# A change to a kernel

A Trainium2 kernel in raw Bass. Each change is traced through the code before it is run; then its result is given, and at the end why.

## The inputs

From the reference program:

~~~python
kernel_name = 'mk_vit_tower_d1_tok_img768_r4_3ce28e'
~~~

The reference program's inputs, by name, type and shape:

~~~text
x: float32 [64, 3, 64, 64]
L0_tok_gamma: float32 [3840]
L0_tok_beta: float32 [3840]
L0_tok_W: float32 [3840, 192]
L0_tok_b: float32 [192]
L0_attn_W_qkv: float32 [192, 576]
L0_attn_b_qkv: float32 [576]
L0_attn_W_proj: float32 [192, 192]
L0_attn_b_proj: float32 [192]
L0_attn_W_gp: float32 [192, 49]
L0_attn_alpha: float32 []
L0_ffn_v_w: float32 [192]
L0_ffn_v_b: float32 []
L0_ffn_gate_w: float32 [192, 8]
L0_ffn_gate_b: float32 [8]
L0_ffn_w1: float32 [8, 192, 768]
L0_ffn_b1: float32 [8, 768]
L0_ffn_w2: float32 [8, 768, 192]
L0_ffn_b2: float32 [8, 192]
L0_ffn_out_w: float32 [2, 192]
L0_ffn_out_b: float32 [192]
L0_ffn_bk_scale: float32 [192]
~~~

## The kernel

This version passes the check below. Parts that the changes do not touch are left out, as marked.

~~~python
from contextlib import ExitStack
import concourse.bass as bass
from concourse import mybir
F32 = mybir.dt.float32
F32R = mybir.dt.float32r
BF16 = mybir.dt.bfloat16
I32 = mybir.dt.int32
U32 = mybir.dt.uint32
ACT = mybir.ActivationFunctionType
ALU = mybir.AluOpType
AX = mybir.AxisListType
P = 128
IMAGES, PLACES, D = 64, 16, 192
TOKENS = IMAGES * PLACES
TILES = TOKENS // P
HALF = TILES // 2
RING = 4
SPLIT = 2
HT = HALF * P
LO = 128
HI = D - LO
SHIFTS = 5
FEATURES = 3840
CHUNKS = 8
INNER = 6
EDGE = 96
CROWS = [P] * INNER + [EDGE] * 2
GROUPS = 49
VG = D + GROUPS
E, F = 8, 768
FC = F // P
FH = F // 2
TOP = 2
BLOCKS = (TOP * TOKENS - E) // P + E
BCOLS = BLOCKS + 1
FAR = 2 * TOP * TOKENS
RAW = 2
BR = 96
EPS = 1e-5
SCALE = float(D) ** -0.5
C_ID, C_DIAG, C_TRI, C_ONE = 0, 128, 256, 384
C_MULT = 512
C_EXP = C_MULT + CHUNKS
C_THR = C_EXP + E
C_RESET = C_THR + E
C_BLK = C_RESET + E * TILES
C_BLK128 = C_BLK + BCOLS
C_TILE = C_BLK128 + BCOLS
C_PART = C_TILE + TOP * TILES
C_OFF = C_PART + 1
C_ALL = C_OFF + P
def tower(nc, pixels, mult_w, edge_w, gammas_betas, tok_b, wqkv, wpg, b_proj, alpha, gate, w1, bias1, w2, b2, spec_w, bk,
          consts, out):
    hn2_rows = nc.dram_tensor("hn2_rows", (TOKENS, D), F32, kind="Internal").ap()
    y_rows = nc.dram_tensor("y_rows", (TOP * TOKENS, D), F32, kind="Internal").ap()
    with ExitStack() as ctx:
        def sb(name, shape, dt=F32):
            return ctx.enter_context(nc.sbuf_tensor(name, shape, dt))
        def sem(name):
            return ctx.enter_context(nc.semaphore(name))
        bank = [ctx.enter_context(nc.psum_tensor(f"bank{i}", [P, 512], F32)) for i in range(5, 8)]
        psT = ctx.enter_context(nc.psum_tensor("psT", [P, 4, 512], F32))
        psE = ctx.enter_context(nc.psum_tensor("psE", [P, 512], F32))
        b0, b1, b2k, b3 = (psT[:, i, :] for i in range(4))
        b4 = psE[:, :]
        b5, b6, b7 = (t[:, :] for t in bank)
        cst = sb("cst", [P, C_ALL])
        sizes = [2 * TOKENS, TOKENS, 2 * D, CHUNKS * (D + 1), SHIFTS * D, SHIFTS * D, TILES * D, D]
        with nc.sbuf_tensor("X", [P, CHUNKS, TOKENS], F32) as X, nc.sbuf_tensor("early", [P, sum(sizes)], F32) as early:
# ... lines 70 to 72 left out
        raw = shared[:, 0:RAW * F].rearrange("p (a f) -> p a f", a=RAW)
        w1bh = sb("w1bh", [P, E, F], F32R)
        w1ah = sb("w1ah", [P, E, F], F32R)
# ... lines 76 to 80 left out
        part = [early[:, starts[i]:starts[i + 1]] for i in range(len(sizes))]
# ... lines 82 to 122 left out
        hT = qk[:, 1, 0:F].rearrange("p (c n) -> p c n", n=P)
# ... lines 124 to 138 left out
        vT = sb("vT", [TILES, P])
        lg = sb("lg", [P, TILES, E])
        gate_st = sb("gate_st", [P, 3, TILES])
        pr = sb("pr", [P, TILES, E])
        m8 = sb("m8", [P, TILES, 8])
        i8 = sb("i8", [P, TILES, 8], U32)
        cw = sb("cw", [P, TOP, TILES])
        idxf = sb("idxf", [P, TOP, TILES])
        oh = sb("oh", [P, TOP, TILES, E])
        ohp = sb("ohp", [P, TOP, TILES, E])
        M = sb("M", [P, TILES, E])
# ... lines 150 to 154 left out
        slots = sb("slots", [P, 3, TOP * TILES])
        sloti = sb("sloti", [P, 2, TOP * TILES], I32)
        gidr = sb("gidr", [P, BCOLS], I32)
        offb = sb("offb", [P, P], BF16)
        offs = sb("offs", [P, TOP * TILES], BF16)
        JH, JB = TOP * TILES * P // 2, TOP * TILES * BCOLS
        ohoff = shared[:, 0:JH].bitcast(BF16).rearrange("p (r n) -> p r n", n=P)
        ohblk = shared[:, JH:JH + JB].rearrange("p (r n) -> p r n", n=BCOLS)
        tabr = shared[:, JH + JB:JH + 2 * JB].bitcast(BF16).rearrange("p (r a n) -> p r a n", a=2, n=BCOLS)
        tab = sb("tab", [P, 5, BCOLS])
        gid = sb("gid", [P, BCOLS], I32)
        sid = sb("sid", [P, BCOLS], I32)
        cur = sb("cur", [P, 2], I32)
# ... lines 168 to 170 left out
        nblk = sb("nblk", [1, 2], I32)
# ... lines 172 to 179 left out
        add = sb("add", [P, PLACES, 2])
        ch = sb("ch", [P, PLACES, 2])
        chj = sb("chj", [P, PLACES, 2])
        chd = sb("chd", [P, 2, PLACES])
        back = sb("back", [IMAGES, PLACES, 2])
        z = sb("z", [IMAGES, 2, PLACES])
        zz = sb("zz", [IMAGES, 4, PLACES])
        xg = sb("xg", [P, D])
        xah = sb("xah", [P, P], F32R)
        xal = sb("xal", [P, P], F32R)
        xbb = sb("xbb", [P, P], F32R)
        xbh = sb("xbh", [P, P], F32R)
        ysb = sb("ysb", [P, D])
# ... lines 193 to 196 left out
        ident = cst[:, C_ID:C_ID + P]
        diag = cst[:, C_DIAG:C_DIAG + P]
        ones = cst[:, C_ONE:C_ONE + P]
        half = [slice(0, HALF), slice(HALF, TILES)]
        cols = [slice(0, HT), slice(HT, TOKENS)]
        names = """s_cst s_gb s_tokb s_qkv s_wp s_bpr s_alpha s_gate s_b2 s_sw d_b1 d_bias s_w2 s_bk
            v_weff a_sq v_chain p_chain p_prod p_acc pe_w t_sum t_bias v_bias v_h p_hb pe_hT a_hT pe_qk av_qk a_q v_qk pe_vg a_vp a_gelu
            v_gsub a_gexp v_gw pe_gwT a_gwT pe_wvT a_wvT pe_wg a_wg
            pe_s pe_gw v_csub a_cexp v_A pe_AT a_AT pe_o v_h1 d_hn2 pe_h2T v_hT pe_gate v_v pe_vT a_vT d_v
            v_lsub a_lexp v_M pe_rank v_tabr pe_tab v_tab v_emap p_ones a_sig v_sig v_comb pe_combT v_feat d_feat v_sw
            a_combT d_gather pe_xT a_xh pe_up0 pe_up1 a_ge pe_hgT v_hgT pe_y v_y d_scatter pe_base v_base
            d_yb0 d_yb1 d_yb2 d_yb3 v_out d_out p_gidx p_sidx p_pass p_col v_sq p_done p_hi p_lo p_b1 v_xl v_cmul a_Aw a_hn v_nmr v_offs p_off v_hnb a_off v_var a_sd""".split()
        S = {n: sem(n) for n in dict.fromkeys(names)}
        d_x = [sem(f"d_x{c}") for c in range(CHUNKS)]
        d_raw = [sem(f"d_raw{i}") for i in range(RAW)]
# ... lines 212 to 214 left out
        def _(sp):
            sp.dma_start(cst[:, :], consts).then_inc(S["s_cst"], 16)
            sp.dma_start(gb[:, :, :, :], gammas_betas).then_inc(S["s_gb"], 16)
            for c in range(CHUNKS):
# ... lines 219 to 255 left out
            def second_weights(e):
                sp.dma_start(w2s[:, e * FC:(e + 1) * FC, :],
                             w2[e].rearrange("(c p) d -> p c d", p=P)).then_inc(S["s_w2"], 16)
# ... lines 259 to 285 left out
        def _(pool):
# ... lines 287 to 318 left out
            pool.tensor_tensor(colsum, weff[:, 0, 0:D], weff[:, 1, 0:D], ALU.add).then_inc(S["p_col"], 1)
# ... lines 320 to 322 left out
                pool.tensor_tensor(colsum[0:k], colsum[0:k], weff[0:k, c, 0:D], ALU.add).then_inc(S["p_col"], 1)
# ... lines 324 to 331 left out
            pool.tensor_copy(b1h[:, :], b1r[:, :]).then_inc(S["p_b1"], 1)
            pool.wait_ge(S["p_b1"], 1)
            pool.tensor_tensor(b1l[:, :], b1r[:, :], b1h[:, :].bitcast(F32), ALU.subtract).then_inc(S["p_b1"], 1)
# ... lines 335 to 339 left out
            for c in range(2 * E):
                e = c % E
                if c > 0:
                    pool.wait_ge(S["p_lo"], c)
                pool.wait_ge(d_raw[c % RAW], 32 * (c // RAW + 1))
                hi = (w1ah if c < E else w1bh)[:, e, :]
                pool.tensor_copy(hi, raw[:, c % RAW, :]).then_inc(S["p_hi"], 1)
                pool.wait_ge(S["p_hi"], c + 1)
                k = P if c < E else HI
                pool.tensor_tensor((w1al if c < E else w1bl)[0:k, e, :], raw[0:k, c % RAW, :],
                                   hi[0:k].bitcast(F32), ALU.subtract).then_inc(S["p_lo"], 1)
            pool.wait_ge(S["pe_o"], 2)
            pool.wait_ge(S["p_lo"], 2 * E)
            pool.memset(feat[:, :], 1.0).then_inc(S["p_ones"], 1)
            pool.wait_ge(S["v_tab"], 1)
            pool.wait_ge(S["v_emap"], 1)
            pool.wait_ge(S["d_hn2"], 32)
            m = pool.value_load(nblk[0:1, 1:2], min_val=TOP * TOKENS // P - 2, max_val=BLOCKS - 2)
            last_row = pool.to_reg(TOP * TOKENS - 1)
            def gather(b):
                pool.tensor_copy(cur[:, 0:1], gid[:, bass.ds(b, 1)]).then_inc(S["p_gidx"], 1)
                pool.wait_ge(S["p_gidx"], b + 1)
                pool.sem_inc(S["p_pass"], 1)
                pool.indirect_dma_start(xg[:, :], None, hn2_rows,
                                        bass.IndirectOffsetOnAxis(cur[:, 0:1], 0)
                                        ).then_inc(S["d_gather"], 16)
            def scatter(b):
                pool.wait_ge(S["v_y"], b + 1)
                pool.sem_inc(S["p_pass"], 1)
                pool.tensor_copy(cur[:, 1:2], sid[:, bass.ds(b, 1)]).then_inc(S["p_sidx"], 1)
                pool.wait_ge(S["p_sidx"], b + 1)
                pool.sem_inc(S["p_pass"], 1)
                pool.indirect_dma_start(y_rows, bass.IndirectOffsetOnAxis(cur[:, 1:2], 0), ysb[:, :], None,
                                        bounds_check=last_row, oob_is_err=False
                                        ).then_inc(S["d_scatter"], 16)
            gather(0)
            for b in range(1, 3):
                pool.wait_ge(S["pe_xT"], b)
                gather(b)
            with pool.Fori(0, m) as i:
                pool.wait_ge(S["pe_xT"], i + 3)
                pool.sem_inc(S["p_pass"], 1)
                gather(i + 3)
                scatter(i)
            scatter(m)
            scatter(m + 1)
            pool.wait_ge(S["d_scatter"], m * 16 + 32)
            pool.sem_inc(S["p_done"], 1)
        @block.scalar
        def _(act):
# ... lines 390 to 395 left out
            act.wait_ge(S["v_var"], 1)
            act.activation(st[:, 6, :], st[:, 5, :], ACT.Sqrt).then_inc(S["a_sd"], 1)
            def deviation(f, turn):
                act.wait_ge(S["v_var"], turn)
                act.activation(sd[:, half[f]], var[:, half[f]], ACT.Sqrt).then_inc(S["a_sd"], 1)
            def norm_rows(src, f):
                for t in range(f * HALF + SPLIT, (f + 1) * HALF):
                    act.activation(hn[:, t, :], src[:, t, :], ACT.Identity, bias=nmr[:, t:t + 1],
                                   scale=rstd[:, t:t + 1]).then_inc(S["a_hn"], 1)
            act.wait_ge(S["pe_wvT"], 1)
            act.activation(wvTa[:, :], b7[:, 0:D + 1], ACT.Copy).then_inc(S["a_wvT"], 1)
            act.activation(wvTb[:, :], b7[0:HI, 256:256 + D + 1], ACT.Copy).then_inc(S["a_wvT"], 1)
            act.wait_ge(S["pe_wg"], 1)
            act.activation(wga[:, :], b7[:, 0:VG], ACT.Copy).then_inc(S["a_wg"], 1)
            act.activation(wgb[:, :], b7[0:HI + 1, 256:256 + VG], ACT.Copy).then_inc(S["a_wg"], 1)
            for f in range(2):
                deviation(f, f + 2)
                act.wait_ge(S["v_nmr"], f + 1)
                norm_rows(h, f)
            for f in range(2):
                act.wait_ge(S["pe_hT"], f + 1)
                act.activation(hnTa[:, cols[f]], (b7, b4)[f], ACT.Copy).then_inc(S["a_hT"], 1)
            for f in range(2):
                act.wait_ge(S["pe_qk"], 3 * f + 1)
                act.activation(q0[:, cols[f]], b0, ACT.Copy).then_inc(S["a_q"], 1)
                act.wait_ge(S["pe_qk"], 3 * f + 2)
                act.activation(k0[:, cols[f]], b1, ACT.Copy).then_inc(S["a_q"], 1)
                act.wait_ge(S["pe_vg"], f + 1)
                act.activation(gw[:, half[f], :].rearrange("p (a b) g -> p a b g", b=2), vg[:, :, :, D:VG],
                               ACT.Gelu).then_inc(S["a_gelu"], 1)
                act.activation(vp[:, half[f], :].rearrange("p (a b) g -> p a b g", b=2), vg[:, :, :, 0:D],
                               ACT.Copy).then_inc(S["a_vp"], 1)
            act.wait_ge(S["s_alpha"], 16)
            act.activation(sig[:, 1:2], sig[:, 0:1], ACT.Exp, scale=-1.0).then_inc(S["a_sig"], 1)
            for f in range(2):
                act.wait_ge(S["v_gsub"], f + 1)
                act.activation(gw[:, half[f], :], gw[:, half[f], :], ACT.Exp).then_inc(S["a_gexp"], 1)
            for f in range(2):
                act.wait_ge(S["pe_gwT"], f + 1)
                act.activation(gwT[:, cols[f]], (b0, b1)[f][0:GROUPS, :], ACT.Copy).then_inc(S["a_gwT"], 1)
            for f in range(2):
                act.wait_ge(S["v_csub"], f + 1)
                act.activation(ct[:, half[f], :], ct[:, half[f], :], ACT.Exp).then_inc(S["a_cexp"], 1)
            for f in range(2):
                act.wait_ge(S["pe_AT"], f + 1)
                act.activation(AT[:, half[f], :].rearrange("p t n -> p (t n)"), (b0, b1)[f],
                               ACT.Copy).then_inc(S["a_AT"], 1)
            for f in range(2):
                deviation(f, f + 4)
                act.wait_ge(S["v_nmr"], f + 3)
                norm_rows(hb, f)
            for f in range(2):
                act.wait_ge(S["pe_h2T"], f + 1)
                act.activation(hnTa[:, cols[f]], (b7, b4)[f], ACT.Copy).then_inc(S["a_hT"], 1)
            act.wait_ge(S["v_lsub"], 1)
            act.activation(pr[:, :, :], lg[:, :, :], ACT.Exp).then_inc(S["a_lexp"], 1)
            act.wait_ge(S["pe_vT"], 1)
            act.activation(vT[:, :], b4[0:TILES, 0:P], ACT.Copy).then_inc(S["a_vT"], 1)
            for f in range(2):
                act.wait_ge(S["pe_combT"], f + 1)
                act.activation(combT[:, cols[f]], (b5, b6)[f][0:E, :], ACT.Copy).then_inc(S["a_combT"], 1)
            act.wait_ge(S["v_emap"], 1)
            n = act.value_load(nblk[0:1, 0:1], min_val=TOP * TOKENS // P, max_val=BLOCKS)
            def high_x(b):
                act.activation(xah[:, :], b7[:, 0:P], ACT.Copy).then_inc(S["a_xh"], 1)
                act.activation(xbb[0:HI, :], b7[0:HI, P:2 * P], ACT.Copy).then_inc(S["a_xh"], 1)
                act.wait_ge(S["a_xh"], b * 3 + 2)
                act.activation(xbh[0:HI, :], xbb[0:HI, :].bitcast(F32), ACT.Copy).then_inc(S["a_xh"], 1)
            def gelu(part):
                act.activation(hg[:, part * FH:(part + 1) * FH], (b0, b1)[part][:, 0:FH],
                               ACT.Gelu_apprx_tanh).then_inc(S["a_ge"], 1)
# ... lines 467 to 484 left out
        def _(dve):
            count = [0]
            def link(ins):
                count[0] += 1
                ins.then_inc(S["v_chain"], 1)
                dve.wait_ge(S["v_chain"], count[0])
# ... lines 491 to 494 left out
            def sum_squares(c):
                k = CROWS[c]
                dve.wait_ge(S["a_sq"], c + 1)
                mult = cst[0:k, C_MULT + c:C_MULT + c + 1]
                if c == 0:
                    ins = dve.tensor_scalar(sqsum[:, :], Xsq[:, 0, :], mult, None, ALU.mult)
                else:
                    dve.wait_ge(S["v_sq"], c)
                    ins = dve.scalar_tensor_tensor(sqsum[0:k], Xsq[0:k, c % 2, :], mult, sqsum[0:k], ALU.mult, ALU.add)
                ins.then_inc(S["v_sq"], 1)
# ... lines 505 to 531 left out
            dve.tensor_scalar(st[:, 5, :], st[:, 2, :], EPS, None, ALU.add).then_inc(S["v_var"], 1)
# ... lines 533 to 555 left out
                dve.tensor_scalar(var[:, half[f]], mv[:, half[f], 1], EPS, None, ALU.add).then_inc(S["v_var"], 1)
# ... lines 557 to 560 left out
                dve.sem_inc(S["v_nmr"], 1)
# ... lines 562 to 631 left out
            gv = psT[:, 2:4, 0:HALF * 16].rearrange("p f (t n) -> p f t n", n=16)
            by = lambda a: a.rearrange("p (f t) -> p f t", f=2)
            dve.tensor_scalar(by(vcl[:, :]), gv[:, :, :, E], -3.0, 3.0, ALU.max, ALU.min).then_inc(S["v_v"], 1)
            link(dve.tensor_reduce(by(gate_st[:, 0, :]), gv[:, :, :, 0:E], AX.X, ALU.max))
            dve.tensor_tensor(lg[:, :, :].rearrange("p (f t) e -> p f t e", f=2), gv[:, :, :, 0:E],
                              by(gate_st[:, 0, :]).unsqueeze(3).broadcast_to([P, 2, HALF, E]),
                              ALU.subtract).then_inc(S["v_lsub"], 1)
            dve.wait_ge(S["a_lexp"], 1)
            link(dve.tensor_reduce(gate_st[:, 1, :], pr[:, :, :], AX.X, ALU.add))
            link(dve.reciprocal(gate_st[:, 2, :], gate_st[:, 1, :]))
            link(dve.tensor_tensor(pr[:, :, :], pr[:, :, :],
                                   gate_st[:, 2, :].unsqueeze(2).broadcast_to([P, TILES, E]), ALU.mult))
            for t in range(TILES):
                ins = dve.max(m8[:, t, :], pr[:, t, :])
            link(ins)
            for t in range(TILES):
                ins = dve.max_index(i8[:, t, :], m8[:, t, :], pr[:, t, :])
            link(ins)
            link(dve.tensor_copy(idxf[:, :, :], i8[:, :, 0:TOP].rearrange("p t j -> p j t")))
            link(dve.tensor_tensor(oh[:, :, :, :].rearrange("p j t e -> p (j t) e"),
                                   idxf[:, :, :].rearrange("p j t -> p (j t)").unsqueeze(2).broadcast_to(
                                       [P, TOP * TILES, E]),
                                   cst[:, C_EXP:C_EXP + E].unsqueeze(1).broadcast_to([P, TOP * TILES, E]),
                                   ALU.is_equal))
            dve.tensor_tensor(M[:, :, :], oh[:, 0], oh[:, 1], ALU.add).then_inc(S["v_M"], 1)
            link(dve.tensor_tensor(gate_st[:, 0, :], m8[:, :, 0], m8[:, :, 1], ALU.add))
            link(dve.reciprocal(gate_st[:, 1, :], gate_st[:, 0, :]))
            link(dve.tensor_tensor(cw[:, :, :], m8[:, :, 0:TOP].rearrange("p t j -> p j t"),
                                   gate_st[:, 1, :].unsqueeze(1).broadcast_to([P, TOP, TILES]), ALU.mult))
            dve.wait_ge(S["pe_rank"], 1)
            tot = b3[:, 0:E * TILES]
            pre = b3[:, 256:256 + E * TILES]
            fl = lambda a: a.rearrange("p e t -> p (e t)")
            link(dve.tensor_tensor_scan(fl(incl[:, :, :]), cst[:, C_RESET:C_RESET + E * TILES], tot, 0.0,
                                        ALU.mult, ALU.add))
# ... lines 667 to 679 left out
            link(dve.tensor_copy(sloti[:, 0, :], slots[:, 0, :]))
            link(dve.tensor_scalar(sloti[:, 1, :], sloti[:, 0, :], P - 1, None, ALU.bitwise_and))
            link(dve.tensor_copy(slots[:, 1, :], sloti[:, 1, :]))
            dve.tensor_copy(offs[:, :], slots[:, 1, :])
            link(dve.tensor_tensor(slots[:, 2, :], slots[:, 0, :], slots[:, 1, :], ALU.subtract))
            dve.wait_ge(S["p_lo"], 2 * E)
            JT = TOP * TILES
            dve.tensor_tensor(ohoff[:, :, :], offs[:, :].unsqueeze(2).broadcast_to([P, JT, P]),
                              offb[:, :].unsqueeze(1).broadcast_to([P, JT, P]), ALU.is_equal)
            link(dve.tensor_tensor(ohblk[:, :, :], slots[:, 2, :].unsqueeze(2).broadcast_to([P, JT, BCOLS]),
                                   cst[:, C_BLK128:C_BLK128 + BCOLS].unsqueeze(1).broadcast_to([P, JT, BCOLS]),
                                   ALU.is_equal))
            dve.tensor_scalar(tabr[:, :, 0, :], ohblk[:, :, :], cst[:, C_PART:C_PART + 1], None, ALU.mult)
            dve.tensor_tensor(tabr[:, :, 1, :], ohblk[:, :, :],
                              cst[:, C_TILE:C_TILE + JT].unsqueeze(2).broadcast_to([P, JT, BCOLS]),
                              ALU.mult).then_inc(S["v_tabr"], 1)
# ... lines 696 to 705 left out
            dve.scalar_tensor_tensor(sid[:, :], tab[:, 2, :], -1.0, tab[:, 3, :], ALU.add, ALU.add)
            link(dve.tensor_scalar(gidr[:, :], tab[:, 2, :], -1.0, 0.0, ALU.add, ALU.max))
            dve.tensor_scalar(gid[:, :], gidr[:, :], TOKENS - 1, None, ALU.bitwise_and).then_inc(S["v_tab"], 1)
            for j in range(TOP):
                ins = dve.tensor_tensor(combt[:, j], oh[:, j], cw[:, j, :].unsqueeze(2).broadcast_to([P, TILES, E]),
                                        ALU.mult)
            link(ins)
# ... lines 713 to 719 left out
            dve.tensor_scalar(a4[:, :, 1, 0], v4[:, :, 1], -1.0, None, ALU.mult)
            link(dve.memset(add[:, :, 1], -1.0))
            link(dve.tensor_copy(ch[:, 0, :], add[:, 0, :]))
            for n in range(1, PLACES):
                link(dve.tensor_tensor_reduce(chj[:, n, :], ch[:, n - 1, :], ch[:, n - 1, :], 1.0, 0.0, ALU.mult,
                                              ALU.add, chd[:, 0, n:n + 1]))
                link(dve.reciprocal(chd[:, 1, n:n + 1], chd[:, 0, n:n + 1]))
                link(dve.scalar_tensor_tensor(ch[:, n, :], ch[:, n - 1, :], chd[:, 1, n:n + 1], add[:, n, :],
                                              ALU.mult, ALU.add))
            c4 = ch[:, :, :].rearrange("p (a b) c -> p a b c", b=2)
            link(dve.tensor_scalar(c4[:, :, 1, 0], c4[:, :, 1, 0], -1.0, None, ALU.mult))
            link(dve.tensor_copy(back[:, :, :], ch[IMAGES:P, ::-1, :]))
# ... lines 732 to 739 left out
            link(dve.scalar_tensor_tensor(z[:, 1, :], zz[:, 1, :], -1.0, zz[:, 3, :], ALU.mult, ALU.mult))
            link(dve.tensor_scalar(z[:, :, :], z[:, :, :], -10.0, 10.0, ALU.max, ALU.min))
            dve.sem_inc(S["v_feat"], 1)
            m = dve.value_load(nblk[0:1, 1:2], min_val=TOP * TOKENS // P - 2, max_val=BLOCKS - 2)
            def low_x(b):
                dve.wait_ge(S["a_xh"], b * 3 + 2)
                dve.tensor_tensor(xal[:, :], b7[:, 0:P], xah[:, :].bitcast(F32), ALU.subtract)
                dve.tensor_tensor(xbb[HI:P, :], b7[0:HI, P:2 * P], xbb[0:HI, :].bitcast(F32),
                                  ALU.subtract).then_inc(S["v_xl"], 1)
            def take_h(b):
                for part in range(2):
                    dve.wait_ge(S["pe_hgT"], b * 2 + part + 1)
                    dve.tensor_copy(hT[:, 3 * part:3 * part + 3, :].rearrange("p c n -> p (c n)"),
                                    (b2k, b3)[part][:, 0:FH]).then_inc(S["v_hgT"], 1)
            def take_y(b):
                dve.wait_ge(S["pe_y"], b + 1)
                dve.tensor_copy(ysb[:, :], b4[:, 0:D]).then_inc(S["v_y"], 1)
            low_x(0)
            low_x(1)
            take_h(0)
            low_x(2)
            take_y(0)
            with dve.Fori(0, m) as i:
                take_h(i + 1)
                low_x(i + 3)
                dve.wait_ge(S["d_scatter"], i * 16 + 16)
                take_y(i + 1)
            take_h(m + 1)
            dve.wait_ge(S["d_scatter"], m * 16 + 16)
            take_y(m + 1)
            for t in range(TILES):
# ... lines 771 to 785 left out
        def _(pe):
            tview = psT[:, :, :].rearrange("p a (b n) -> p a b n", b=2)
            def tok(t):
                return slice(t * P, (t + 1) * P)
# ... lines 790 to 806 left out
            V = 2 * D
# ... lines 808 to 830 left out
            for f in range(2):
# ... lines 832 to 845 left out
                for t in range(HALF):
                    dst = vg[:, t // 2, t % 2, 0:VG]
                    T = f * HALF + t
# ... lines 849 to 851 left out
            for f in range(2):
                pe.wait_ge(S["a_q"], 2 * f + 2)
                pe.wait_ge(S["v_qk"], f + 1)
                for t in range(HALF):
                    T = f * HALF + t
# ... lines 857 to 866 left out
            for f in range(2):
                pe.wait_ge(S["a_gwT"], f + 1)
                for t in range(HALF):
                    T = f * HALF + t
                    mm = pe.matmul((b6, b5)[f][:, tok(t)], gwT[:, tok(T)], gwT[:, tok(T)], start=True, stop=True)
                mm.then_inc(S["pe_gw"], 1)
            for f in range(2):
# ... lines 874 to 879 left out
                for t in range(HALF):
                    T = f * HALF + t
# ... lines 882 to 885 left out
            for f in range(2):
                pe.wait_ge(S["v_hnb"], f + 3)
                pe.wait_ge(S["a_hn"], (f + 3) * (HALF - SPLIT))
                for t in range(HALF):
                    pe.transpose((b7, b4)[f][:, tok(t)], hn[:, f * HALF + t, 0:LO], ident)
                for t in range(HALF):
                    mm = pe.transpose((b0, b1)[f][0:HI, tok(t)], hn[:, f * HALF + t, LO:D], ident)
                mm.then_inc(S["pe_h2T"], 1)
                pe.wait_ge(S["a_hT"], f + 3)
                pe.wait_ge(S["v_hT"], f + 3)
                for t in range(HALF):
                    T = f * HALF + t
# ... lines 898 to 902 left out
            pe.wait_ge(S["v_v"], 1)
            pe.transpose(b4[0:TILES, 0:P], vcl[:, :], ident).then_inc(S["pe_vT"], 1)
            pe.wait_ge(S["v_M"], 1)
            mo = M[:, :, :].rearrange("p t e -> p e t")
            pe.matmul(b3[:, 0:E * TILES], ones, mo, start=True, stop=True)
            pe.matmul(b3[:, 256:256 + E * TILES], cst[:, C_TRI:C_TRI + P], mo, start=True,
                      stop=True).then_inc(S["pe_rank"], 1)
            pe.wait_ge(S["v_tabr"], 1)
            JT = TOP * TILES
            for r in range(JT):
                mm = pe.matmul(b2k[:, 0:2 * BCOLS], ohoff[:, r, :], tabr[:, r, :, :].rearrange("p a b -> p (a b)"),
                               start=(r == 0), stop=(r == JT - 1))
# ... lines 915 to 925 left out
            def expert(b):
                return pe.value_load(emap[0:1, bass.ds(b, 1)], min_val=0, max_val=E - 1)
            first = expert(0)
            last_expert = pe.alloc_register("last_expert")
            pe.reg_mov(last_expert, first)
            def turn_x():
                pe.transpose(b7[:, 0:P], xg[:, 0:LO], ident)
                pe.transpose(b7[0:HI, P:2 * P], xg[:, LO:D], ident).then_inc(S["pe_xT"], 1)
            def up(part, e, b):
                dst = (b0, b1)[part][:, 0:FH]
                fs = slice(part * FH, (part + 1) * FH)
                pe.matmul(dst, xah[:, :], w1ah[:, bass.ds(e, 1), fs], start=True, stop=False)
                pe.matmul(dst, xah[:, :], w1al[:, bass.ds(e, 1), fs], start=False, stop=False)
                pe.matmul(dst, xbh[0:HI + 2, :], w1bl[:, bass.ds(e, 1), fs], start=False, stop=False)
                if part == 0:
                    pe.wait_ge(S["v_xl"], b + 1)
                pe.matmul(dst, xal[:, :], w1ah[:, bass.ds(e, 1), fs], start=False, stop=False)
                pe.matmul(dst, xbb[:, :], w1bh[:, bass.ds(e, 1), fs], start=False,
                          stop=True).then_inc(S[f"pe_up{part}"], 1)
            def turn_h():
                for c in range(FC):
                    part = c // 3
                    mm = pe.transpose((b2k, b3)[part][:, (c % 3) * P:(c % 3 + 1) * P], hg[:, c * P:(c + 1) * P],
                                      ident)
                    if c % 3 == 2:
                        mm.then_inc(S["pe_hgT"], 1)
            def down(e):
                for c in range(FC):
                    mm = pe.matmul(b4[:, 0:D], hT[:, c, :], w2s[:, bass.ds(e * FC + c, 1), :], start=(c == 0),
                                   stop=(c == FC - 1))
                mm.then_inc(S["pe_y"], 1)
            pe.wait_ge(S["d_gather"], 16)
            pe.wait_ge(S["a_vT"], 1)
            turn_x()
            pe.wait_ge(S["a_xh"], 3)
            up(0, first, 0)
            up(1, first, 0)
            pe.wait_ge(S["d_gather"], 32)
            turn_x()
            with pe.Fori(1, n) as i:
                e_down = pe.snap(last_expert, min_val=0, max_val=E - 1)
                e_up = expert(i)
                pe.reg_mov(last_expert, e_up)
                pe.wait_ge(S["a_xh"], i * 3 + 3)
                up(0, e_up, i)
                pe.wait_ge(S["a_ge"], i * 2)
                pe.wait_ge(S["v_tab"], 1)
                turn_h()
                up(1, e_up, i)
                pe.wait_ge(S["d_gather"], i * 16 + 32)
                turn_x()
                pe.wait_ge(S["v_hgT"], i * 2)
                down(e_down)
            pe.wait_ge(S["a_ge"], n * 2)
            turn_h()
            pe.wait_ge(S["v_hgT"], n * 2)
            down(pe.snap(last_expert, min_val=0, max_val=E - 1))
            pe.wait_ge(S["a_combT"], 2)
# ... lines 984 to 1002 left out
    mult = np.broadcast_to((1 + side[:, None] + side[None, :])[:, :, None], (16, 16, 3)).reshape(INNER, P)
# ... lines 1004 to 1021 left out
    rows = lambda z: z.reshape(64, 3, 4, 16, 4).transpose(3, 1, 0, 2, 4).reshape(48, TOKENS)
# ... lines 1023 to 1043 left out
def kernel(**inputs):
# ... lines 1045 to 1050 left out
    def vec(v):
        a, b = lay_rows(v)
        full = _np.zeros((CHUNKS, P, SHIFTS), v.dtype)
        full[:INNER] = a[..., 0]
        full[INNER:, :EDGE, 0] = b[..., 0]
        return full.transpose(1, 0, 2)
# ... lines 1057 to 1071 left out
    for name, a in laid.items():
        a = _np.ascontiguousarray(a)
        arrays[f"in_{name}_dram"] = a
        args.append(nc.dram_tensor(f"in_{name}_dram", a.shape, _mybir.dt.from_np(a.dtype), kind="ExternalInput").ap())
    args.append(nc.dram_tensor("out_0_dram", (TOKENS, D), _mybir.dt.float32, kind="ExternalOutput").ap())
# ... lines 1077 to 1080 left out
~~~

## The check

Each version is built for the chip and then run in the instruction-level simulator with its race detector on. The run must end, and the outputs must be finite and agree with the reference within bounds. A version can fail by a data race, a semaphore race, a deadlock, NaN or inf, wrong values, a read of memory that it has not written, or a refusal by the build. The simulator fills memory that was never written with NaN and refuses most reads of bytes that still belong to an earlier tile.

## Change 1, to the kernel above

~~~diff
--- before.py
+++ after.py
@@ -142,6 +142,7 @@
         pr = sb("pr", [P, TILES, E])
         m8 = sb("m8", [P, TILES, 8])
         i8 = sb("i8", [P, TILES, 8], U32)
+        best = sb("best", [P, TOP, TILES])
         cw = sb("cw", [P, TOP, TILES])
         idxf = sb("idxf", [P, TOP, TILES])
         oh = sb("oh", [P, TOP, TILES, E])
@@ -156,7 +157,6 @@
         sloti = sb("sloti", [P, 2, TOP * TILES], I32)
         gidr = sb("gidr", [P, BCOLS], I32)
         offb = sb("offb", [P, P], BF16)
-        offs = sb("offs", [P, TOP * TILES], BF16)
         JH, JB = TOP * TILES * P // 2, TOP * TILES * BCOLS
         ohoff = shared[:, 0:JH].bitcast(BF16).rearrange("p (r n) -> p r n", n=P)
         ohblk = shared[:, JH:JH + JB].rearrange("p (r n) -> p r n", n=BCOLS)
@@ -184,6 +184,7 @@
         back = sb("back", [IMAGES, PLACES, 2])
         z = sb("z", [IMAGES, 2, PLACES])
         zz = sb("zz", [IMAGES, 4, PLACES])
+        xg_first = sb("xg_first", [P, D])
         xg = sb("xg", [P, D])
         xah = sb("xah", [P, P], F32R)
         xal = sb("xal", [P, P], F32R)
@@ -205,7 +206,7 @@
             pe_s pe_gw v_csub a_cexp v_A pe_AT a_AT pe_o v_h1 d_hn2 pe_h2T v_hT pe_gate v_v pe_vT a_vT d_v
             v_lsub a_lexp v_M pe_rank v_tabr pe_tab v_tab v_emap p_ones a_sig v_sig v_comb pe_combT v_feat d_feat v_sw
             a_combT d_gather pe_xT a_xh pe_up0 pe_up1 a_ge pe_hgT v_hgT pe_y v_y d_scatter pe_base v_base
-            d_yb0 d_yb1 d_yb2 d_yb3 v_out d_out p_gidx p_sidx p_pass p_col v_sq p_done p_hi p_lo p_b1 v_xl v_cmul a_Aw a_hn v_nmr v_offs p_off v_hnb a_off v_var a_sd""".split()
+            d_yb0 d_yb1 d_yb2 d_yb3 v_out d_out p_gidx p_sidx p_pass p_col v_sq p_done p_hi p_lo p_b1 v_xl a_hi v_blk a_tabr a_top v_top v_cmul a_Aw a_hn v_nmr v_offs p_off v_hnb a_off v_var a_sd""".split()
         S = {n: sem(n) for n in dict.fromkeys(names)}
         d_x = [sem(f"d_x{c}") for c in range(CHUNKS)]
         d_raw = [sem(f"d_raw{i}") for i in range(RAW)]
@@ -343,8 +344,11 @@
                     pool.wait_ge(S["p_lo"], c)
                 pool.wait_ge(d_raw[c % RAW], 32 * (c // RAW + 1))
                 hi = (w1ah if c < E else w1bh)[:, e, :]
-                pool.tensor_copy(hi, raw[:, c % RAW, :]).then_inc(S["p_hi"], 1)
-                pool.wait_ge(S["p_hi"], c + 1)
+                if c % 2 == 0:
+                    pool.tensor_copy(hi, raw[:, c % RAW, :]).then_inc(S["p_hi"], 1)
+                    pool.wait_ge(S["p_hi"], c // 2 + 1)
+                else:
+                    pool.wait_ge(S["a_hi"], c // 2 + 1)
                 k = P if c < E else HI
                 pool.tensor_tensor((w1al if c < E else w1bl)[0:k, e, :], raw[0:k, c % RAW, :],
                                    hi[0:k].bitcast(F32), ALU.subtract).then_inc(S["p_lo"], 1)
@@ -356,11 +360,11 @@
             pool.wait_ge(S["d_hn2"], 32)
             m = pool.value_load(nblk[0:1, 1:2], min_val=TOP * TOKENS // P - 2, max_val=BLOCKS - 2)
             last_row = pool.to_reg(TOP * TOKENS - 1)
-            def gather(b):
+            def gather(b, rows):
                 pool.tensor_copy(cur[:, 0:1], gid[:, bass.ds(b, 1)]).then_inc(S["p_gidx"], 1)
                 pool.wait_ge(S["p_gidx"], b + 1)
                 pool.sem_inc(S["p_pass"], 1)
-                pool.indirect_dma_start(xg[:, :], None, hn2_rows,
+                pool.indirect_dma_start(rows[:, :], None, hn2_rows,
                                         bass.IndirectOffsetOnAxis(cur[:, 0:1], 0)
                                         ).then_inc(S["d_gather"], 16)
             def scatter(b):
@@ -372,14 +376,14 @@
                 pool.indirect_dma_start(y_rows, bass.IndirectOffsetOnAxis(cur[:, 1:2], 0), ysb[:, :], None,
                                         bounds_check=last_row, oob_is_err=False
                                         ).then_inc(S["d_scatter"], 16)
-            gather(0)
-            for b in range(1, 3):
-                pool.wait_ge(S["pe_xT"], b)
-                gather(b)
+            gather(0, xg_first)
+            gather(1, xg)
+            pool.wait_ge(S["pe_xT"], 2)
+            gather(2, xg)
             with pool.Fori(0, m) as i:
                 pool.wait_ge(S["pe_xT"], i + 3)
                 pool.sem_inc(S["p_pass"], 1)
-                gather(i + 3)
+                gather(i + 3, xg)
                 scatter(i)
             scatter(m)
             scatter(m + 1)
@@ -402,6 +406,10 @@
                 for t in range(f * HALF + SPLIT, (f + 1) * HALF):
                     act.activation(hn[:, t, :], src[:, t, :], ACT.Identity, bias=nmr[:, t:t + 1],
                                    scale=rstd[:, t:t + 1]).then_inc(S["a_hn"], 1)
+            def high_w1(c):
+                act.wait_ge(d_raw[c % RAW], 32 * (c // RAW + 1))
+                act.activation((w1ah if c < E else w1bh)[:, c % E, :], raw[:, c % RAW, :],
+                               ACT.Copy).then_inc(S["a_hi"], 1)
             act.wait_ge(S["pe_wvT"], 1)
             act.activation(wvTa[:, :], b7[:, 0:D + 1], ACT.Copy).then_inc(S["a_wvT"], 1)
             act.activation(wvTb[:, :], b7[0:HI, 256:256 + D + 1], ACT.Copy).then_inc(S["a_wvT"], 1)
@@ -415,11 +423,15 @@
             for f in range(2):
                 act.wait_ge(S["pe_hT"], f + 1)
                 act.activation(hnTa[:, cols[f]], (b7, b4)[f], ACT.Copy).then_inc(S["a_hT"], 1)
+            act.wait_ge(S["v_h"], 2)
+            act.wait_ge(S["t_bias"], 1)
+            high_w1(1)
             for f in range(2):
                 act.wait_ge(S["pe_qk"], 3 * f + 1)
                 act.activation(q0[:, cols[f]], b0, ACT.Copy).then_inc(S["a_q"], 1)
                 act.wait_ge(S["pe_qk"], 3 * f + 2)
                 act.activation(k0[:, cols[f]], b1, ACT.Copy).then_inc(S["a_q"], 1)
+                high_w1(2 * f + 3)
                 act.wait_ge(S["pe_vg"], f + 1)
                 act.activation(gw[:, half[f], :].rearrange("p (a b) g -> p a b g", b=2), vg[:, :, :, D:VG],
                                ACT.Gelu).then_inc(S["a_gelu"], 1)
@@ -430,27 +442,40 @@
             for f in range(2):
                 act.wait_ge(S["v_gsub"], f + 1)
                 act.activation(gw[:, half[f], :], gw[:, half[f], :], ACT.Exp).then_inc(S["a_gexp"], 1)
+            high_w1(7)
             for f in range(2):
                 act.wait_ge(S["pe_gwT"], f + 1)
                 act.activation(gwT[:, cols[f]], (b0, b1)[f][0:GROUPS, :], ACT.Copy).then_inc(S["a_gwT"], 1)
             for f in range(2):
                 act.wait_ge(S["v_csub"], f + 1)
                 act.activation(ct[:, half[f], :], ct[:, half[f], :], ACT.Exp).then_inc(S["a_cexp"], 1)
+                if f == 0:
+                    high_w1(9)
             for f in range(2):
                 act.wait_ge(S["pe_AT"], f + 1)
                 act.activation(AT[:, half[f], :].rearrange("p t n -> p (t n)"), (b0, b1)[f],
                                ACT.Copy).then_inc(S["a_AT"], 1)
+                if f == 0:
+                    high_w1(11)
             for f in range(2):
                 deviation(f, f + 4)
                 act.wait_ge(S["v_nmr"], f + 3)
                 norm_rows(hb, f)
+                if f == 0:
+                    high_w1(13)
             for f in range(2):
                 act.wait_ge(S["pe_h2T"], f + 1)
                 act.activation(hnTa[:, cols[f]], (b7, b4)[f], ACT.Copy).then_inc(S["a_hT"], 1)
+            high_w1(15)
+            act.wait_ge(S["pe_vT"], 1)
+            act.activation(vT[:, :], b4[0:TILES, 0:P], ACT.Copy).then_inc(S["a_vT"], 1)
             act.wait_ge(S["v_lsub"], 1)
             act.activation(pr[:, :, :], lg[:, :, :], ACT.Exp).then_inc(S["a_lexp"], 1)
-            act.wait_ge(S["pe_vT"], 1)
-            act.activation(vT[:, :], b4[0:TILES, 0:P], ACT.Copy).then_inc(S["a_vT"], 1)
+            act.wait_ge(S["v_top"], 1)
+            act.activation(best[:, :, :], best[:, :, :], ACT.Exp).then_inc(S["a_top"], 1)
+            act.wait_ge(S["v_blk"], 1)
+            act.activation(tabr[:, :, 0, :], ohblk[:, :, :], ACT.Copy,
+                           scale=cst[:, C_PART:C_PART + 1]).then_inc(S["a_tabr"], 1)
             for f in range(2):
                 act.wait_ge(S["pe_combT"], f + 1)
                 act.activation(combT[:, cols[f]], (b5, b6)[f][0:E, :], ACT.Copy).then_inc(S["a_combT"], 1)
@@ -632,20 +657,11 @@
             gv = psT[:, 2:4, 0:HALF * 16].rearrange("p f (t n) -> p f t n", n=16)
             by = lambda a: a.rearrange("p (f t) -> p f t", f=2)
             dve.tensor_scalar(by(vcl[:, :]), gv[:, :, :, E], -3.0, 3.0, ALU.max, ALU.min).then_inc(S["v_v"], 1)
-            link(dve.tensor_reduce(by(gate_st[:, 0, :]), gv[:, :, :, 0:E], AX.X, ALU.max))
-            dve.tensor_tensor(lg[:, :, :].rearrange("p (f t) e -> p f t e", f=2), gv[:, :, :, 0:E],
-                              by(gate_st[:, 0, :]).unsqueeze(3).broadcast_to([P, 2, HALF, E]),
-                              ALU.subtract).then_inc(S["v_lsub"], 1)
-            dve.wait_ge(S["a_lexp"], 1)
-            link(dve.tensor_reduce(gate_st[:, 1, :], pr[:, :, :], AX.X, ALU.add))
-            link(dve.reciprocal(gate_st[:, 2, :], gate_st[:, 1, :]))
-            link(dve.tensor_tensor(pr[:, :, :], pr[:, :, :],
-                                   gate_st[:, 2, :].unsqueeze(2).broadcast_to([P, TILES, E]), ALU.mult))
             for t in range(TILES):
-                ins = dve.max(m8[:, t, :], pr[:, t, :])
+                ins = dve.max(m8[:, t, :], gv[:, t // HALF, t % HALF, 0:E])
             link(ins)
             for t in range(TILES):
-                ins = dve.max_index(i8[:, t, :], m8[:, t, :], pr[:, t, :])
+                ins = dve.max_index(i8[:, t, :], m8[:, t, :], gv[:, t // HALF, t % HALF, 0:E])
             link(ins)
             link(dve.tensor_copy(idxf[:, :, :], i8[:, :, 0:TOP].rearrange("p t j -> p j t")))
             link(dve.tensor_tensor(oh[:, :, :, :].rearrange("p j t e -> p (j t) e"),
@@ -654,13 +670,15 @@
                                    cst[:, C_EXP:C_EXP + E].unsqueeze(1).broadcast_to([P, TOP * TILES, E]),
                                    ALU.is_equal))
             dve.tensor_tensor(M[:, :, :], oh[:, 0], oh[:, 1], ALU.add).then_inc(S["v_M"], 1)
-            link(dve.tensor_tensor(gate_st[:, 0, :], m8[:, :, 0], m8[:, :, 1], ALU.add))
-            link(dve.reciprocal(gate_st[:, 1, :], gate_st[:, 0, :]))
-            link(dve.tensor_tensor(cw[:, :, :], m8[:, :, 0:TOP].rearrange("p t j -> p j t"),
-                                   gate_st[:, 1, :].unsqueeze(1).broadcast_to([P, TOP, TILES]), ALU.mult))
+            dve.tensor_tensor(lg[:, :, :].rearrange("p (f t) e -> p f t e", f=2), gv[:, :, :, 0:E],
+                              by(m8[:, :, 0]).unsqueeze(3).broadcast_to([P, 2, HALF, E]),
+                              ALU.subtract).then_inc(S["v_lsub"], 1)
+            dve.tensor_tensor(best[:, :, :], m8[:, :, 0:TOP].rearrange("p t j -> p j t"),
+                              m8[:, :, 0].unsqueeze(1).broadcast_to([P, TOP, TILES]),
+                              ALU.subtract).then_inc(S["v_top"], 1)
             dve.wait_ge(S["pe_rank"], 1)
-            tot = b3[:, 0:E * TILES]
-            pre = b3[:, 256:256 + E * TILES]
+            tot = b5[:, 0:E * TILES]
+            pre = b5[:, 256:256 + E * TILES]
             fl = lambda a: a.rearrange("p e t -> p (e t)")
             link(dve.tensor_tensor_scan(fl(incl[:, :, :]), cst[:, C_RESET:C_RESET + E * TILES], tot, 0.0,
                                         ALU.mult, ALU.add))
@@ -680,16 +698,15 @@
             link(dve.tensor_copy(sloti[:, 0, :], slots[:, 0, :]))
             link(dve.tensor_scalar(sloti[:, 1, :], sloti[:, 0, :], P - 1, None, ALU.bitwise_and))
             link(dve.tensor_copy(slots[:, 1, :], sloti[:, 1, :]))
-            dve.tensor_copy(offs[:, :], slots[:, 1, :])
             link(dve.tensor_tensor(slots[:, 2, :], slots[:, 0, :], slots[:, 1, :], ALU.subtract))
             dve.wait_ge(S["p_lo"], 2 * E)
             JT = TOP * TILES
-            dve.tensor_tensor(ohoff[:, :, :], offs[:, :].unsqueeze(2).broadcast_to([P, JT, P]),
-                              offb[:, :].unsqueeze(1).broadcast_to([P, JT, P]), ALU.is_equal)
             link(dve.tensor_tensor(ohblk[:, :, :], slots[:, 2, :].unsqueeze(2).broadcast_to([P, JT, BCOLS]),
                                    cst[:, C_BLK128:C_BLK128 + BCOLS].unsqueeze(1).broadcast_to([P, JT, BCOLS]),
                                    ALU.is_equal))
-            dve.tensor_scalar(tabr[:, :, 0, :], ohblk[:, :, :], cst[:, C_PART:C_PART + 1], None, ALU.mult)
+            dve.sem_inc(S["v_blk"], 1)
+            for r in range(JT):
+                dve.tensor_scalar(ohoff[:, r, :], offb[:, :], slots[:, 1, r:r + 1], None, ALU.is_equal)
             dve.tensor_tensor(tabr[:, :, 1, :], ohblk[:, :, :],
                               cst[:, C_TILE:C_TILE + JT].unsqueeze(2).broadcast_to([P, JT, BCOLS]),
                               ALU.mult).then_inc(S["v_tabr"], 1)
@@ -706,6 +723,16 @@
             dve.scalar_tensor_tensor(sid[:, :], tab[:, 2, :], -1.0, tab[:, 3, :], ALU.add, ALU.add)
             link(dve.tensor_scalar(gidr[:, :], tab[:, 2, :], -1.0, 0.0, ALU.add, ALU.max))
             dve.tensor_scalar(gid[:, :], gidr[:, :], TOKENS - 1, None, ALU.bitwise_and).then_inc(S["v_tab"], 1)
+            dve.wait_ge(S["a_lexp"], 1)
+            dve.wait_ge(S["a_top"], 1)
+            link(dve.tensor_reduce(gate_st[:, 1, :], pr[:, :, :], AX.X, ALU.add))
+            link(dve.reciprocal(gate_st[:, 2, :], gate_st[:, 1, :]))
+            link(dve.tensor_tensor(best[:, :, :], best[:, :, :],
+                                   gate_st[:, 2, :].unsqueeze(1).broadcast_to([P, TOP, TILES]), ALU.mult))
+            link(dve.tensor_tensor(gate_st[:, 0, :], best[:, 0, :], best[:, 1, :], ALU.add))
+            link(dve.reciprocal(gate_st[:, 1, :], gate_st[:, 0, :]))
+            link(dve.tensor_tensor(cw[:, :, :], best[:, :, :],
+                                   gate_st[:, 1, :].unsqueeze(1).broadcast_to([P, TOP, TILES]), ALU.mult))
             for j in range(TOP):
                 ins = dve.tensor_tensor(combt[:, j], oh[:, j], cw[:, j, :].unsqueeze(2).broadcast_to([P, TILES, E]),
                                         ALU.mult)
@@ -720,12 +747,45 @@
             dve.tensor_scalar(a4[:, :, 1, 0], v4[:, :, 1], -1.0, None, ALU.mult)
             link(dve.memset(add[:, :, 1], -1.0))
             link(dve.tensor_copy(ch[:, 0, :], add[:, 0, :]))
-            for n in range(1, PLACES):
-                link(dve.tensor_tensor_reduce(chj[:, n, :], ch[:, n - 1, :], ch[:, n - 1, :], 1.0, 0.0, ALU.mult,
-                                              ALU.add, chd[:, 0, n:n + 1]))
-                link(dve.reciprocal(chd[:, 1, n:n + 1], chd[:, 0, n:n + 1]))
-                link(dve.scalar_tensor_tensor(ch[:, n, :], ch[:, n - 1, :], chd[:, 1, n:n + 1], add[:, n, :],
-                                              ALU.mult, ALU.add))
+            def fraction(start, stop):
+                for n in range(start, stop):
+                    link(dve.tensor_tensor_reduce(chj[:, n, :], ch[:, n - 1, :], ch[:, n - 1, :], 1.0, 0.0, ALU.mult,
+                                                  ALU.add, chd[:, 0, n:n + 1]))
+                    link(dve.reciprocal(chd[:, 1, n:n + 1], chd[:, 0, n:n + 1]))
+                    link(dve.scalar_tensor_tensor(ch[:, n, :], ch[:, n - 1, :], chd[:, 1, n:n + 1], add[:, n, :],
+                                                  ALU.mult, ALU.add))
+            m = dve.value_load(nblk[0:1, 1:2], min_val=TOP * TOKENS // P - 2, max_val=BLOCKS - 2)
+            def low_x(b):
+                dve.wait_ge(S["a_xh"], b * 3 + 2)
+                dve.tensor_tensor(xal[:, :], b7[:, 0:P], xah[:, :].bitcast(F32), ALU.subtract)
+                dve.tensor_tensor(xbb[HI:P, :], b7[0:HI, P:2 * P], xbb[0:HI, :].bitcast(F32),
+                                  ALU.subtract).then_inc(S["v_xl"], 1)
+            def take_h(b):
+                for part in range(2):
+                    dve.wait_ge(S["pe_hgT"], b * 2 + part + 1)
+                    dve.tensor_copy(hT[:, 3 * part:3 * part + 3, :].rearrange("p c n -> p (c n)"),
+                                    (b2k, b3)[part][:, 0:FH]).then_inc(S["v_hgT"], 1)
+            def take_y(b):
+                dve.wait_ge(S["pe_y"], b + 1)
+                dve.tensor_copy(ysb[:, :], b4[:, 0:D]).then_inc(S["v_y"], 1)
+            fraction(1, 4)
+            low_x(0)
+            fraction(4, 7)
+            low_x(1)
+            fraction(7, 9)
+            take_h(0)
+            low_x(2)
+            take_y(0)
+            fraction(9, 12)
+            take_h(1)
+            low_x(3)
+            dve.wait_ge(S["d_scatter"], 16)
+            take_y(1)
+            fraction(12, PLACES)
+            take_h(2)
+            low_x(4)
+            dve.wait_ge(S["d_scatter"], 32)
+            take_y(2)
             c4 = ch[:, :, :].rearrange("p (a b) c -> p a b c", b=2)
             link(dve.tensor_scalar(c4[:, :, 1, 0], c4[:, :, 1, 0], -1.0, None, ALU.mult))
             link(dve.tensor_copy(back[:, :, :], ch[IMAGES:P, ::-1, :]))
@@ -740,26 +800,7 @@
             link(dve.scalar_tensor_tensor(z[:, 1, :], zz[:, 1, :], -1.0, zz[:, 3, :], ALU.mult, ALU.mult))
             link(dve.tensor_scalar(z[:, :, :], z[:, :, :], -10.0, 10.0, ALU.max, ALU.min))
             dve.sem_inc(S["v_feat"], 1)
-            m = dve.value_load(nblk[0:1, 1:2], min_val=TOP * TOKENS // P - 2, max_val=BLOCKS - 2)
-            def low_x(b):
-                dve.wait_ge(S["a_xh"], b * 3 + 2)
-                dve.tensor_tensor(xal[:, :], b7[:, 0:P], xah[:, :].bitcast(F32), ALU.subtract)
-                dve.tensor_tensor(xbb[HI:P, :], b7[0:HI, P:2 * P], xbb[0:HI, :].bitcast(F32),
-                                  ALU.subtract).then_inc(S["v_xl"], 1)
-            def take_h(b):
-                for part in range(2):
-                    dve.wait_ge(S["pe_hgT"], b * 2 + part + 1)
-                    dve.tensor_copy(hT[:, 3 * part:3 * part + 3, :].rearrange("p c n -> p (c n)"),
-                                    (b2k, b3)[part][:, 0:FH]).then_inc(S["v_hgT"], 1)
-            def take_y(b):
-                dve.wait_ge(S["pe_y"], b + 1)
-                dve.tensor_copy(ysb[:, :], b4[:, 0:D]).then_inc(S["v_y"], 1)
-            low_x(0)
-            low_x(1)
-            take_h(0)
-            low_x(2)
-            take_y(0)
-            with dve.Fori(0, m) as i:
+            with dve.Fori(2, m) as i:
                 take_h(i + 1)
                 low_x(i + 3)
                 dve.wait_ge(S["d_scatter"], i * 16 + 16)
@@ -891,6 +932,7 @@
                 for t in range(HALF):
                     mm = pe.transpose((b0, b1)[f][0:HI, tok(t)], hn[:, f * HALF + t, LO:D], ident)
                 mm.then_inc(S["pe_h2T"], 1)
+            for f in range(2):
                 pe.wait_ge(S["a_hT"], f + 3)
                 pe.wait_ge(S["v_hT"], f + 3)
                 for t in range(HALF):
@@ -904,10 +946,11 @@
             pe.transpose(b4[0:TILES, 0:P], vcl[:, :], ident).then_inc(S["pe_vT"], 1)
             pe.wait_ge(S["v_M"], 1)
             mo = M[:, :, :].rearrange("p t e -> p e t")
-            pe.matmul(b3[:, 0:E * TILES], ones, mo, start=True, stop=True)
-            pe.matmul(b3[:, 256:256 + E * TILES], cst[:, C_TRI:C_TRI + P], mo, start=True,
+            pe.matmul(b5[:, 0:E * TILES], ones, mo, start=True, stop=True)
+            pe.matmul(b5[:, 256:256 + E * TILES], cst[:, C_TRI:C_TRI + P], mo, start=True,
                       stop=True).then_inc(S["pe_rank"], 1)
             pe.wait_ge(S["v_tabr"], 1)
+            pe.wait_ge(S["a_tabr"], 1)
             JT = TOP * TILES
             for r in range(JT):
                 mm = pe.matmul(b2k[:, 0:2 * BCOLS], ohoff[:, r, :], tabr[:, r, :, :].rearrange("p a b -> p (a b)"),
@@ -928,9 +971,9 @@
             first = expert(0)
             last_expert = pe.alloc_register("last_expert")
             pe.reg_mov(last_expert, first)
-            def turn_x():
-                pe.transpose(b7[:, 0:P], xg[:, 0:LO], ident)
-                pe.transpose(b7[0:HI, P:2 * P], xg[:, LO:D], ident).then_inc(S["pe_xT"], 1)
+            def turn_x(rows):
+                pe.transpose(b7[:, 0:P], rows[:, 0:LO], ident)
+                pe.transpose(b7[0:HI, P:2 * P], rows[:, LO:D], ident).then_inc(S["pe_xT"], 1)
             def up(part, e, b):
                 dst = (b0, b1)[part][:, 0:FH]
                 fs = slice(part * FH, (part + 1) * FH)
@@ -956,12 +999,12 @@
                 mm.then_inc(S["pe_y"], 1)
             pe.wait_ge(S["d_gather"], 16)
             pe.wait_ge(S["a_vT"], 1)
-            turn_x()
+            turn_x(xg_first)
             pe.wait_ge(S["a_xh"], 3)
             up(0, first, 0)
             up(1, first, 0)
             pe.wait_ge(S["d_gather"], 32)
-            turn_x()
+            turn_x(xg)
             with pe.Fori(1, n) as i:
                 e_down = pe.snap(last_expert, min_val=0, max_val=E - 1)
                 e_up = expert(i)
@@ -973,7 +1016,7 @@
                 turn_h()
                 up(1, e_up, i)
                 pe.wait_ge(S["d_gather"], i * 16 + 32)
-                turn_x()
+                turn_x(xg)
                 pe.wait_ge(S["v_hgT"], i * 2)
                 down(e_down)
             pe.wait_ge(S["a_ge"], n * 2)
~~~

### Trace

1. Hunks in order.
   - New SBUF `best`, 128 B per partition; `offs` removed; new `xg_first`, 768 B.
   - Semaphores `a_hi v_blk a_tabr a_top v_top` are added.
   - Pool: odd `c` takes the high half of w1 from ACT; `gather` takes a destination; gathers 0 and 1 lose the wait between them.
   - ACT: `high_w1`, moved `vT`, the `best` exponent, and half of `tabr`.
   - DVE: top-2 straight from PSUM `gv`; rank read from b5; `ohoff` row by row; gate weights after `v_tab`; the fraction interleaved with blocks 0 to 2; loop from 2.
   - PE: transposes for both halves, then gate; rank into b5; `a_tabr` wait; `turn_x(rows)`.

2. Pool and ACT sharing w1. Pool at c=0 copies and waits `p_hi` 1. At c=1 it waits `a_hi` 1, and at c=15 it waits `a_hi` 8. ACT issues c = 1, 3, 5, 7, 9, 11, 13, 15, eight increments in that order. For c=1 `d_raw[1]` must reach 32; for c=15, 32*(7+1)=256. Does the ACT read of `raw` outlive the slot? Pool increments `p_lo` only after `a_hi`, so a reload guarded by `p_lo` follows both reads. The reload lines and the memory shared with X and `early` are left out; ACT waits `v_h` 2, `t_bias` 1 and the DMA itself. No fault in printed lines.

3. Can ACT and Pool block each other? The ACT wait for c=15 needs `p_lo` from c=13, whose high half ACT issued earlier. `norm_rows` and the AT copies need DVE and PE, which in printed lines wait on `p_lo` 16 only before `ohblk`. DVE gets there after `pe_rank`, which needs `v_M`, and this does not need ACT after c=15. No printed cycle; the SP order is left out.

4. PSUM. Gate results sit in b2/b3, read as `gv`. Formerly rank overwrote b3 after `v_M`; now `lg` reads `gv` after `v_M`. Does PE overwrite it? Rank writes b5 and vT writes b4. The table matmul into b2 waits `v_tabr`, issued on DVE after `lg`. b5 is next used for combT, after DVE has read the rank. VectorE reading one PSUM tensor is legal, and `max` sees E=8 values. Closed.

5. PE loop split. f=0 uses b7 and b0; f=1 uses b4 and b1. Each is disjoint from the gate output in b2/b3, and the `a_hT` and `v_hT` waits at 3 and 4 remain. `vT` into b4 follows the second gate, whose `a_hT` 4 covers the ACT read of b4. Closed.

6. Gating arithmetic. `best` = exp(m8 - m8[0]), divided by the sum of exp(lg), then renormalised over two: the same as before. `a_lexp` and `a_top` are both waited before use. `ohoff` compares bf16 0..127 with the fp32 scalar `slots[:, 1, r]`; that scalar was completed by a `link`. `tabr[:, :, 0, :]` is written by ACT after `v_blk`, which follows a linked `ohblk`; PE waits `a_tabr` and `v_tabr`. Closed.

7. DVE interleave. BLOCKS = 2040//128 + 8 = 23, and m is at least 14. Before the loop it runs low_x 0..4, take_h 0..2 and take_y 0..2, with `d_scatter` 16 before take_y(1) and 32 before take_y(2). Loop i=2 does take_h(3), low_x(5), waits 48, take_y(3). The last trip i=m-1 waits m*16, and the tail waits m*16+16. Pool scatters 0 and 1 need only `v_y` 1 and 2, given before those waits. Counts agree.

8. Gathers. Before: `pool.wait_ge(S["pe_xT"], b)` stood ahead of gathers 1 and 2. PE's first `turn_x` waits `d_gather` 16, so gather 0 had landed before gather 1 was issued. Now the lines are `gather(0, xg_first)` and `gather(1, xg)`, back to back. Between them stand only a copy into `cur`, `p_gidx` 2 and an increment of `p_pass`. Neither `p_gidx` nor `p_pass` tells that a DMA has landed.

9. Destinations differ, so the rows do not collide. Does the counter still tell PE which gather landed? Both add 16 to `S["d_gather"]`, and PE waits 16 before `turn_x(xg_first)`. With both in flight, eight increments from gather 0 and eight from gather 1 also make 16. The Trainium skill's DMA page states that the 16 is a sum of increments by engines finishing independently, and that two DMAs in flight sharing one semaphore can pass the first wait early. One queue is no rescue: the page says nothing orders DMAs across the 16 engines. So the wait at 16 can be met by different increments.

10. `cur[:, 0:1]` is a second consequence. Gather 0 takes its offsets from `cur`, and gather 1 rewrites that column with `gid[:, 1]` without a wait on `d_gather`. Is the index read finished by then? The skill places descriptor generation on the Pool's Q7 cores but does not say when the index column has been consumed relative to the next Pool instruction. If the read belongs to the transfer, this is an unordered overwrite; if it has ended at issue, it is ordered. Undecided.

11. Later gathers: gather 2 waits `pe_xT` 2, which follows `d_gather` 32, the full total for both, so that wait is sound. In the loop, `pe_xT` i+3 means that gather i+2 has landed. Only the first pair overlaps.

12. Weighing: memory, banks and counts close elsewhere in printed lines. The shared `d_gather` with two unordered gathers stands on every schedule in which the second is issued before the first completes, and nothing holds it back. The `cur` overwrite is next, as a possible data race. The forecast is a semaphore race at the wait for 16 on `d_gather`.

Verdict before the run: it fails with a semaphore race (chance of passing: 17 in 100).

### Result

The version failed with a data race.

~~~text
RaceCondition: Single-core race (core 0)
WRITE(cur) without proper synchronization with prior op READ(cur) that updates d_gather to 16, but this WRITE only waited on d_gather >= 0.
Prior Instruction I-349 :  PL DMACopy out=[dt.float32@xg_first_set:[[192, 128], [1, 192]]] in=[dt.float32@hn2_rows_set:[[192, 1024], [1, 192]], dt.int32@cur_set:[[2, 128], [1, 1]], R[Pool_last_index_347]] queue=qPoolDynamic mode=Copy oob_is_err=True cce_op=AluOpType.bypass single_packet=False ant_dge_precooked=False  update:S[d_gather]+=16
Current Instruction I-350 :  PL TensorCopy out=[dt.int32@cur_set:[[2, 128], [1, 1]]] in=[dt.int32@gid_set+1:[[24, 128], [1, 1]]]  update:S[p_gidx]++1
~~~

## Trying a fix

Step 10 left this undecided: I-349 is `gather(0, xg_first)`, whose DMA reads `cur[:, 0:1]` until `d_gather` 16, and I-350 is the copy for `gather(1, xg)`, waiting `d_gather` 0. Gather 0 needs its own index column and, for step 9, its own semaphore; restoring the removed wait would undo the overlap.

~~~diff
--- before.py
+++ after.py
@@ -165,5 +165,5 @@
         gid = sb("gid", [P, BCOLS], I32)
         sid = sb("sid", [P, BCOLS], I32)
-        cur = sb("cur", [P, 2], I32)
+        cur = sb("cur", [P, 3], I32)
         emt = sb("emt", [1, BCOLS, E])
         emtf = sb("emtf", [1, BCOLS])
@@ -206,5 +206,5 @@
             pe_s pe_gw v_csub a_cexp v_A pe_AT a_AT pe_o v_h1 d_hn2 pe_h2T v_hT pe_gate v_v pe_vT a_vT d_v
             v_lsub a_lexp v_M pe_rank v_tabr pe_tab v_tab v_emap p_ones a_sig v_sig v_comb pe_combT v_feat d_feat v_sw
-            a_combT d_gather pe_xT a_xh pe_up0 pe_up1 a_ge pe_hgT v_hgT pe_y v_y d_scatter pe_base v_base
+            a_combT d_first d_gather pe_xT a_xh pe_up0 pe_up1 a_ge pe_hgT v_hgT pe_y v_y d_scatter pe_base v_base
             d_yb0 d_yb1 d_yb2 d_yb3 v_out d_out p_gidx p_sidx p_pass p_col v_sq p_done p_hi p_lo p_b1 v_xl a_hi v_blk a_tabr a_top v_top v_cmul a_Aw a_hn v_nmr v_offs p_off v_hnb a_off v_var a_sd""".split()
         S = {n: sem(n) for n in dict.fromkeys(names)}
@@ -361,11 +361,11 @@
             m = pool.value_load(nblk[0:1, 1:2], min_val=TOP * TOKENS // P - 2, max_val=BLOCKS - 2)
             last_row = pool.to_reg(TOP * TOKENS - 1)
-            def gather(b, rows):
-                pool.tensor_copy(cur[:, 0:1], gid[:, bass.ds(b, 1)]).then_inc(S["p_gidx"], 1)
+            def gather(b, rows, col=0, landed="d_gather"):
+                pool.tensor_copy(cur[:, col:col + 1], gid[:, bass.ds(b, 1)]).then_inc(S["p_gidx"], 1)
                 pool.wait_ge(S["p_gidx"], b + 1)
                 pool.sem_inc(S["p_pass"], 1)
                 pool.indirect_dma_start(rows[:, :], None, hn2_rows,
-                                        bass.IndirectOffsetOnAxis(cur[:, 0:1], 0)
-                                        ).then_inc(S["d_gather"], 16)
+                                        bass.IndirectOffsetOnAxis(cur[:, col:col + 1], 0)
+                                        ).then_inc(S[landed], 16)
             def scatter(b):
                 pool.wait_ge(S["v_y"], b + 1)
@@ -377,5 +377,5 @@
                                         bounds_check=last_row, oob_is_err=False
                                         ).then_inc(S["d_scatter"], 16)
-            gather(0, xg_first)
+            gather(0, xg_first, 2, "d_first")
             gather(1, xg)
             pool.wait_ge(S["pe_xT"], 2)
@@ -998,5 +998,5 @@
                                    stop=(c == FC - 1))
                 mm.then_inc(S["pe_y"], 1)
-            pe.wait_ge(S["d_gather"], 16)
+            pe.wait_ge(S["d_first"], 16)
             pe.wait_ge(S["a_vT"], 1)
             turn_x(xg_first)
@@ -1004,5 +1004,5 @@
             up(0, first, 0)
             up(1, first, 0)
-            pe.wait_ge(S["d_gather"], 32)
+            pe.wait_ge(S["d_gather"], 16)
             turn_x(xg)
             with pe.Fori(1, n) as i:
@@ -1016,5 +1016,5 @@
                 turn_h()
                 up(1, e_up, i)
-                pe.wait_ge(S["d_gather"], i * 16 + 32)
+                pe.wait_ge(S["d_gather"], i * 16 + 16)
                 turn_x(xg)
                 pe.wait_ge(S["v_hgT"], i * 2)
~~~

Gathers 0 and 1 now share no index column, destination or semaphore. Gather 2 still waits `pe_xT` 2, which follows `d_gather` 16, so column 0 and `xg` are free. The last PE trip, i = n-1, waits n*16, and gathers 1 to n supply exactly that. The risks are a left-out wait on `d_gather`, one more semaphore, and a second fault in the interleaved DVE lines or the `raw` sharing. The printed lines show none, so a pass is likelier. Chance of passing: 80 in 100.

The patched version passed the check.

The run confirms the separate index column and the `d_first` counts together; no run tested either hunk alone, and the patched version was not run on a chip. It cures the reported race and still lets gathers 0 and 1 be in flight together. The separate column alone would leave the shared count of step 9.

"share no index column, destination or semaphore" is too wide: both copies still count on `p_gidx` and both gathers increment `p_pass`. "gathers 1 to n supply exactly that" takes `m` as `n` - 2, a guess at the left-out lines that fill `nblk`.

## Why change 1 failed

The deciding rule comes from the message: the offset read of an indirect DMA counts as open until the DMA's completion is shown, here by a wait for its semaphore. The `p_gidx` wait orders the first copy before the first DMA, not that DMA before the second copy.

In the passing kernel `pool.wait_ge(S["pe_xT"], b)` protected the column.

For a chip this pair is unclear. The Trainium skill says that a pair of Q7 cores generates the descriptors and that consecutive Pool instructions are no barrier between cores; that alone does not settle when the offset column has been consumed.

The trace in hindsight. Step 10 reached the exact pair, then left it "Undecided", and step 12 ranked it below the semaphore. The assumption was that the read might end at issue. `cur[:, 0:1]` is an operand of an instruction whose only completion signal is `d_gather`, so that was the signal to look for before the next copy. Order decided the ranking too: the copy into `cur` precedes the second DMA, so the overwrite is met before two gathers can share the counter.

The fault of step 9 is well founded. The increments of gather 1 were ordered neither after the PE wait for 16 nor after the increments of gather 0 that it counted. The first run stopped before showing it, and no run showed it alone. In the patched version gather 0 counts on `d_first`, and gather 2 is issued only after `pe_xT` 2.

Step 7 is wrong that scatters 0 and 1 "need only `v_y` 1 and 2": on Pool, `scatter(0)` also follows `pe_xT` 3 and `gather(3, xg)`, and `scatter(1)` follows `pe_xT` 4. Step 1 has the size of `best` wrong: TOP * TILES = 16 fp32 values are 64 B per partition, not 128 B. Neither mattered here.

To carry over. When a wait between two indirect DMAs is removed because their destinations now differ, check the offset buffer as well: a rewrite of it needs a wait that follows the earlier DMA's completion semaphore or, on Pool, an explicit drain between the two. Check any shared completion count too: a DMA's increments must be ordered after any wait that does not count them, or after the increments which that wait counts. Where neither holds, a separate semaphore is one cure; a wait for the full total of the DMAs in flight is another.
